# A change to a kernel

A Trainium2 kernel in raw Bass. Each change is traced through the code before it is run; then its result is given, and at the end why.

## The inputs

From the reference program:

~~~python
kernel_name = 'mk_cond_seq_d1_seqx_r2_45b632'
~~~

The reference program's inputs, by name, type and shape:

~~~text
x: float32 [2, 2048, 512]
cond_1024: float32 [2, 512]
L0_cond_Wqkv: float32 [512, 1536]
L0_cond_Wproj: float32 [512, 512]
L0_cond_bproj: float32 [512]
L0_cond_W1: float32 [512, 2048]
L0_cond_b1: float32 [2048]
L0_cond_W2: float32 [2048, 512]
L0_cond_b2: float32 [512]
L0_cond_g1: float32 [512]
L0_cond_be1: float32 [512]
L0_cond_g2: float32 [512]
L0_cond_be2: float32 [512]
L0_cond_Wada: float32 [512, 3072]
L0_cond_bada: float32 [3072]
~~~

## The kernel

This version passes the check below. Parts that the changes do not touch are left out, as marked.

~~~python
from contextlib import ExitStack
import concourse.bass as bass
from concourse import mybir
F32 = mybir.dt.float32
F32R = mybir.dt.float32r
BF16 = mybir.dt.bfloat16
ACT = mybir.ActivationFunctionType
ALU = mybir.AluOpType
AX = mybir.AxisListType
P = 128
BATCH, SEQ, D = 2, 2048, 512
HEADS, HD = 16, 32
HID = 4 * D
TOK = BATCH * SEQ
KT = D // P
HT = HID // P
CH = 512
NCH = TOK // CH
TT = CH // P
GH = P // HD
NG = BATCH * HEADS // GH
# ... lines 22 to 27 left out
V_BADA, V_G1, V_BE1, V_G2, V_BE2, V_B1 = 0, 24, 28, 32, 36, 40
V_ROWS = 56
M_SHA, M_SCA, M_GTA, M_SHM, M_SCM, M_GTM = 0, 4, 8, 12, 16, 20
def raw(ap):
    return ap.bitcast(F32)
def terms(a_hi, a_lo, b_hi, b_lo):
    return ((a_hi, b_hi), (a_lo, b_hi), (a_hi, b_lo))
def await_count(eng, carrier, sem, value):
    eng.wait_ge(sem, value)
    eng.sem_inc(carrier, 1)
class Common:
    def __init__(self, nc, ctx):
        def sb(name, shape, dt=F32):
            return ctx.enter_context(nc.sbuf_tensor(name, shape, dt))
        def dram(name, shape):
            return nc.dram_tensor(name, shape, F32, kind="Internal").ap()
# ... lines 44 to 46 left out
        self.vcol = sb("vcol", [P, V_ROWS])
# ... lines 48 to 50 left out
        self.aff2 = sb("aff2", [P, BATCH, 2, KT])
# ... lines 52 to 55 left out
        self.x2 = dram("x2_scratch", (TOK, D))
        self.xm2 = dram("xm2_scratch", (D, TOK))
        self.gates = dram("gate_scratch", (2 * BATCH * KT, P))
        self.o_stored = [ctx.enter_context(nc.semaphore(f"b_o_stored{u}")) for u in range(2)]
        with ExitStack() as staged:
            self.xn = staged.enter_context(nc.sbuf_tensor("xn", [P, TT, D], F32))
            self.y32 = staged.enter_context(nc.sbuf_tensor("y32", [P, 2, CH], F32))
        self.gate = sb("gate", [P, 2, BATCH, D])
        self.gbias = sb("gbias", [P, BATCH, D])
# ... lines 65 to 67 left out
        def sb(name, shape, dt=F32):
            return ctx.enter_context(nc.sbuf_tensor(name, shape, dt))
        def over(*parts):
            with ExitStack() as staged:
                return [staged.enter_context(nc.sbuf_tensor(name, shape, dt)) for name, shape, dt in parts]
        self.w_raw, self.ada, _, self.st_v, self.xs = over(
            ("w_raw", [P, KT, 3 * D], F32), ("ada", [P, KT, 2 * D], F32), ("rest_of_qx", [P, 4 * CH], F32),
            ("st_v", [P, TT, D], F32), ("xs", [P, 2, TT, D], F32))
        self.mod_raw, self.mod_acc = over(("mod_raw", [P, KT, KT, D], F32), ("mod_acc", [P, KT, BATCH, D], F32))
        at = over(*((f"{n}{b}", [P, KT, D], F32R) for b in range(BATCH) for n in ("p_hi", "p_lo")),
                  ("o_hi0", [P, KT, CH], F32R), ("o_lo0", [P, KT, CH], F32R), ("p_raw", [P, KT, D], F32))
        self.p_hi, self.p_lo, self.o_hi, self.o_lo, self.p_raw = at[0:4:2], at[1:4:2], at[4], at[5], at[6]
        at = over(*((n, [P, KT, D], F32) for n in ("under_p_hi0", "p_full0", "under_p_hi1", "p_full1", "under_o_hi0", "o_in0")))
        self.p_full, self.o_in = at[1:4:2], at[5]
# ... lines 82 to 109 left out
        pos, _ = self.plan.steps[s]
# ... lines 111 to 127 left out
        self.batch = [[(pos, h, t, kc, min(CH, (c * TT + t + 1) * P - kc * CH))
                       for kc in range(c + 1)[::-1] for h in range(GH) for t in range(TT)]
                      for pos, c in enumerate(self.order)]
# ... lines 131 to 142 left out
        span, total, spent, at, passed = sum(weight.values()), sum(price), 0, 0, 0
# ... lines 144 to 160 left out
        first = [i for d, i in self.items_at[1] if not d]
# ... lines 162 to 164 left out
        at = 0
# ... lines 166 to 189 left out
    def norm(self, it):
        return not isinstance(it, int) and it[0] == "norm"
# ... lines 192 to 209 left out
    def through(self, pos, more=True):
# ... lines 211 to 220 left out
def phase_qkv(nc, K, E, L, x, cond, wada, bada, vecs, wqkv):
    with ExitStack() as ctx:
        def sb(name, shape, dt=F32):
            return ctx.enter_context(nc.sbuf_tensor(name, shape, dt))
        def pb(name, shape):
            return ctx.enter_context(nc.psum_tensor(name, shape, F32))
        def sem(name):
            return ctx.enter_context(nc.semaphore(name))
        NT = 3 * D // P
        w_raw, ada, xs, xn, y32, st_v = E.w_raw, E.ada, E.xs, K.xn, K.y32, E.st_v
# ... lines 231 to 235 left out
        xm_hi = sb("xm_hi", [P, 2, KT, CH], F32R)
        xm_lo = sb("xm_lo", [P, 2, KT, CH], F32R)
# ... lines 238 to 251 left out
        tp = [pb(f"tp{i}", [P, CH]) for i in range(2)]
        acc = [pb(f"acc{i}", [P, CH]) for i in range(4)]
# ... lines 254 to 260 left out
        w_loaded = [sem(f"a_w_loaded_{n}") for n in "qkv"]
        w_hi_ready = sem("a_w_hi_ready")
        w_split = [sem(f"a_w_split_{n}") for n in "qkv"]
# ... lines 264 to 266 left out
        x_loaded = [sem(f"a_x_loaded{u}") for u in range(2)]
# ... lines 268 to 271 left out
        tp_ready = sem("a_tp_ready")
        tp_free = sem("a_tp_free")
        xm_ready = sem("a_xm_ready")
        acc_ready = sem("a_acc_ready")
        acc_free = sem("a_acc_free")
# ... lines 277 to 294 left out
        held = sem("a_wait_carrier")
        held_dve = sem("a_dve_wait_carrier")
        block = ctx.enter_context(nc.Block())
# ... lines 298 to 331 left out
            def load_x(n, u):
                sp.dma_start(xs[:, u, :, :], x[n * CH:(n + 1) * CH, :].rearrange("(t p) d -> p t d", p=P)).then_inc(x_loaded[u], 16)
# ... lines 334 to 408 left out
        def _(act):
# ... lines 410 to 422 left out
            def std(n):
                act.wait_ge(var_ready, n + 1)
                nc.scalar.activation(sd[:, :], ve[:, :], ACT.Sqrt).then_inc(sd_ready, 1)
            def body(n, u, more):
# ... lines 427 to 451 left out
        def _(dve):
            links = [0]
            def link(ins):
                links[0] += 1
                ins.then_inc(first_chain, 1)
                dve.wait_ge(first_chain, links[0])
# ... lines 458 to 470 left out
            def statistics(n, u):
                dve.wait_ge(x_loaded[u], (n // 2) * 16 + 16)
                for t in range(TT):
                    ins = nc.vector.bn_stats(bst[:, t, :], xs[:, u, t, :])
                lk(n, 1, ins)
                for t in range(TT):
                    ins = nc.vector.bn_aggr(mv[:, t, :], bst[:, t, :])
                lk(n, 2, ins)
                nc.vector.tensor_scalar(ve[:, :], mv[:, :, 1], EPS, None, ALU.add).then_inc(var_ready, 1)
            def norm(n, u):
                at = [2]
# ... lines 482 to 492 left out
            def modulate(n, u, t):
                b = n // (NCH // BATCH)
                dve.wait_ge(tp_ready, n * KT + t + 1 + 1)
                nc.vector.tensor_scalar(y32[:, t % 2, :], tp[t % 2][:, :], aff(b, 0, t), aff(b, 1, t),
                                        ALU.mult, ALU.add).then_inc(tp_free, 1)
                dve.wait_ge(tp_free, n * KT + t + 1 + 2)
                nc.vector.tensor_copy(xm_hi[:, u, t, :], y32[:, t % 2, :]).then_inc(xm_ready, 1)
                dve.wait_ge(xm_ready, 2 * (n * KT + t) + 1)
                nc.vector.tensor_tensor(xm_lo[:, u, t, :], y32[:, t % 2, :], raw(xm_hi[:, u, t, :]),
                                        ALU.subtract).then_inc(xm_ready, 1)
# ... lines 503 to 529 left out
            def body(n, u, more):
# ... lines 531 to 560 left out
            def item(i):
                it, src = L.opening[i], mx[bank(i)]
# ... lines 563 to 617 left out
        def _(pe):
# ... lines 619 to 635 left out
            def turn(n, t):
                pe.wait_ge(tp_free, n * KT + t + 1)
                if t == 0:
                    pe.wait_ge(xn_ready, TT * (n + 1))
                for s in range(TT):
                    ins = nc.tensor.transpose(tp[t % 2][:, s * P:(s + 1) * P], xn[:, s, t * P:(t + 1) * P], K.ident[:, :])
                ins.then_inc(tp_ready, 1)
            def first_tiles():
                pe.wait_ge(acc_free, KT)
                pe.wait_ge(w_split[0], 1)
                for t in range(KT):
                    pe.wait_ge(xm_ready, 2 * (t + 1))
                    for j in range(KT):
                        cols = slice(j * P, (j + 1) * P)
# ... lines 650 to 655 left out
            def body(n, u, more):
# ... lines 657 to 659 left out
                for j in range(0 if n else KT, NT):
# ... lines 661 to 665 left out
                    for t in range(KT):
                        if j < 2 * KT:
                            cols = slice(j * P, (j + 1) * P)
                            ops = terms(w_hi[:, t, cols], w_lo[:, t, cols], xm_hi[:, u, t, :], xm_lo[:, u, t, :])
                        else:
                            cols = slice((j - 2 * KT) * P, (j - 2 * KT + 1) * P)
# ... lines 672 to 685 left out
            def modulation(m, part_of, b):
                if m == part_of == b == 0:
                    pe.wait_ge(mod_summed, KT * KT * BATCH)
                at = 2 * ((m * KT + part_of) * BATCH + b)
# ... lines 690 to 717 left out
def phase_attention(nc, K, E, L, wproj, bproj):
    ROWS, MROWS = 3 * HD, 3 * HD + 2
    BUF = 5
# ... lines 721 to 723 left out
    with ExitStack() as ctx:
        def sb(name, shape, dt=F32):
            return ctx.enter_context(nc.sbuf_tensor(name, shape, dt))
        def pb(name, shape):
            return ctx.enter_context(nc.psum_tensor(name, shape, F32))
        def sem(name):
            return ctx.enter_context(nc.semaphore(name))
# ... lines 731 to 767 left out
        o_stored = K.o_stored
# ... lines 769 to 774 left out
        gbias_ready = sem("b_gbias_ready")
# ... lines 776 to 778 left out
        held = sem("b_wait_carrier")
        held_dve = sem("b_dve_wait_carrier")
        held_pool = sem("b_pool_wait_carrier")
        block = ctx.enter_context(nc.Block())
# ... lines 783 to 796 left out
        def ready_count(g, n, more=True):
# ... lines 798 to 807 left out
        def _(sp):
            def place(g):
                return g // (HEADS // GH), g % (HEADS // GH)
            def load_k(g, u, kc):
                b, gg = place(g)
                cols = slice(kc * CH, (kc + 1) * CH)
# ... lines 814 to 860 left out
            def body(g, u, after, more):
# ... lines 862 to 911 left out
        def _(pool):
# ... lines 913 to 921 left out
            def add(g, s, more):
# ... lines 923 to 929 left out
                if L.sums[more].first_add(s):
                    pool.wait_ge(r_ready, r_count(g, 1 if pos == 2 else -1))
                    src = prob[:, (s - 1) % BUF, :, m:]
                else:
                    pool.wait_ge(pool_added, add_count(g, n))
                    src = dst
                nc.gpsimd.tensor_tensor(dst, src, prob[:, s % BUF, :, m:], ALU.add).then_inc(pool_added, 1)
            def body(g, u, after, more):
                for s in range(L.NS):
                    if s in L.selects:
                        select(g, s)
                    if s - 1 in L.sums[more].adds:
                        add(g, s - 1, more)
                if not more:
                    for t in range(KT):
                        pool.wait_ge(o_hi_ready, t + 1)
                        nc.gpsimd.tensor_tensor(E.o_lo[:, t, :], E.o_in[:, t, :], raw(E.o_hi[:, t, :]), ALU.subtract).then_inc(o_lo_ready, 1)
            per_group(nc.gpsimd, body)
        @block.scalar
        def _(act):
# ... lines 950 to 974 left out
            def body(g, u, after, more):
# ... lines 976 to 992 left out
        def _(dve):
# ... lines 994 to 997 left out
            def item(g, pre, ready, it, bank, spare):
# ... lines 999 to 1002 left out
                if kc == L.order[pos]:
                    await_count(dve, held_dve, mx_ready, ready + 1)
                    nc.vector.tensor_tensor_reduce(spare[:, 0:w], bank[:, 0:w], K.mask_row[:, CH - w:], 1.0, LOWEST,
                                                   ALU.add, ALU.max, most).then_inc(mx_free, 1)
# ... lines 1007 to 1009 left out
                if it is L.batch[pos][-1]:
# ... lines 1011 to 1013 left out
            def turn(g, ready, pos, bank):
                n = QC * g + pos
                dve.wait_ge(mx_ready, ready + 1)
                dve.wait_ge(m_stored, 32 * n + 32)
                m = bank[0:E.MROW, 0:P]
                nc.vector.tensor_scalar(m_hi[:, pos % 2, :], m, -1.0, None, ALU.mult).then_inc(m_ready, 1)
                dve.wait_ge(m_ready, 2 * n + 1)
                nc.vector.scalar_tensor_tensor(out=m_lo[:, pos % 2, :], in0=m, scalar=-1.0, in1=raw(m_hi[:, pos % 2, :]),
                                               op0=ALU.mult, op1=ALU.subtract).then_inc(m_ready, 1)
                dve.wait_ge(m_ready, 2 * n + 2)
                dve.sem_inc(mx_free, 1)
# ... lines 1025 to 1027 left out
            def normalise(g, pos, bank):
# ... lines 1029 to 1032 left out
                nc.vector.transpose(bank[:, :].rearrange("p (b i) -> p b i", i=SQ),
                                    r_inv[:, :, :].broadcast_to([P, CH // SQ, SQ])).then_inc(r_spread, 1)
# ... lines 1035 to 1037 left out
                nc.vector.tensor_tensor(o_sb[:, pos % 2, :], o_raw[:, pos % 2, :], bank[:, :], ALU.mult).then_inc(o_done, 1)
                dve.wait_ge(o_done, n + 1 + 2)
            def slot(g, d, i, pos_group, more):
                it, pre, bank = L.queue(more)[i], item_count(g + d, i), mx[i % RING]
                if not L.norm(it):
# ... lines 1043 to 1046 left out
                dve.sem_inc(mx_free, 1)
            def body(g, u, after, more):
# ... lines 1049 to 1061 left out
            def gate_weights():
                dve.wait_ge(gates_loaded, 16 * (1 + BATCH))
                dve.wait_ge(p_loaded, 16)
                for b in range(BATCH):
                    for t in range(KT):
                        ins = nc.vector.tensor_tensor(E.p_full[b][:, t, :], E.p_raw[:, t, :], K.gate[:, 0, b, :], ALU.mult)
                    ins.then_inc(p_ready, 1)
                nc.vector.tensor_tensor(K.gbias[:, :, :], K.gbias[:, :, :], K.gate[:, 0, :, :], ALU.mult).then_inc(gbias_ready, 1)
            def weights_low(b):
                dve.wait_ge(p_hi_ready, 2 * b + 2)
                nc.vector.tensor_tensor(E.p_lo[b][:, :, :], E.p_full[b][:, :, :], raw(E.p_hi[b][:, :, :]), ALU.subtract).then_inc(p_split, 1)
            dve.sem_inc(o_sb_free, 2)
            per_group(nc.vector, body)
        @block.tensor
        def _(pe):
            pe.sem_inc(st_ready, 1)
            pe.sem_inc(pv_done, BUF)
            def item(g, u, it, out, free):
# ... lines 1080 to 1085 left out
                if it is L.batch[pos][0]:
# ... lines 1087 to 1091 left out
            def stream_items(g, u, b, more, at):
                found = L.stream(b, more)
                for rank, (d, i) in enumerate(found):
                    it = L.queue(more)[i]
                    if L.slot(rank, len(found)) in at and not L.norm(it):
# ... lines 1097 to 1109 left out
            def product(g, u, s, more):
# ... lines 1111 to 1120 left out
                for h in range(GH):
                    rows = slice(h * HD, (h + 1) * HD)
# ... lines 1123 to 1134 left out
            def total(g, s, pos, more):
                if not L.sums[more].added(pos):
                    pe.wait_ge(pv_done, pv_count(g, s + 1))
                    pe.sem_inc(r_ready, 1)
# ... lines 1139 to 1145 left out
            def body(g, u, after, more):
# ... lines 1147 to 1158 left out
                        product(g, u, s, more)
            scores(0, 0, 0)
            pe.sem_inc(mx_ready, L.readied[True][L.early])
# ... lines 1162 to 1186 stand in the diff
        sd = sb("p_sd", [P, TT])
        rstd = sb("p_rstd", [P, TT])
# ... lines 1189 to 1194 stand in the diff
        hi_ready = sem("p_hi_ready")
        lo_ready = sem("p_lo_ready")
        xb_ready = sem("p_x_with_bias_ready")
        acc_ready = sem("p_acc_ready")
        x2_ready = sem("p_x2_ready")
        x2_stored = [sem(f"p_x2_stored{u}") for u in range(2)]
        var_ready = sem("p_var_ready")
        sd_ready = sem("p_sd_ready")
        xn_ready = sem("p_xn_ready")
# ... lines 1204 to 1212 stand in the diff
                b = batch(n)
                if b:
                    for u in range(2):
                        sp.wait_ge(K.o_stored[u], 16 * 2 * NG)
                cols = slice((n % (NCH // BATCH)) * CH, (n % (NCH // BATCH) + 1) * CH)
                sp.dma_start(o_in[n % OB][:, :, :], K.o[b * KT:(b + 1) * KT, :, cols].rearrange("g p n -> p g n")).then_inc(o_loaded[n % OB], 16)
            def load_x(n):
                sp.dma_start(xs[:, n % 2, :, :], x[n * CH:(n + 1) * CH, :].rearrange("(t p) d -> p t d", p=P)).then_inc(x_loaded[n % 2], 16)
# ... lines 1221 to 1230 stand in the diff
                    sp.wait_ge(acc_ready, TT * (n + 1))
                    load_o(n + OB)
                if n + 2 < NCH:
# ... lines 1234 to 1247 stand in the diff
                for t in range(KT):
                    pool.wait_ge(hi_ready, KT * (n - 1) + t + 1)
                    nc.gpsimd.tensor_tensor(o_lo[n % OB][:, t, :], o_in[n % OB][:, t, :], raw(o_hi[n % OB][:, t, :]),
                                            ALU.subtract).then_inc(lo_ready, 1)
            def with_bias(n):
                pool.wait_ge(x_loaded[n % 2], 16 * (n // 2) + 16)
                for t in range(TT):
                    nc.gpsimd.tensor_tensor(xs[:, n % 2, t, :], K.gbias[:, batch(n), :], xs[:, n % 2, t, :], ALU.add).then_inc(xb_ready, 1)
            with_bias(0)
            low(1)
            with_bias(1)
            low(2)
            for n in range(NCH):
                if n + OB < NCH:
                    low(n + OB)
                if n + 2 < NCH:
                    with_bias(n + 2)
        @block.scalar
        def _(act):
            def high(n):
                act.wait_ge(o_loaded[n % OB], 16 * (n // OB) + (16 if n % OB else 0))
                for t in range(KT):
                    nc.scalar.activation(o_hi[n % OB][:, t, :], o_in[n % OB][:, t, :], ACT.Copy).then_inc(hi_ready, 1)
# ... lines 1271 to 1284 stand in the diff
            def link(ins):
                links[0] += 1
                ins.then_inc(chain, 1)
                dve.wait_ge(chain, links[0])
            def residual(n):
                for t in range(TT):
# ... lines 1291 to 1297 stand in the diff
                link(ins)
                for t in range(TT):
# ... lines 1300 to 1328 stand in the diff
                    pe.wait_ge(lo_ready, KT * n)
                cols = slice(s * P, (s + 1) * P)
                b = batch(n)
                for t in range(KT):
                    for k, (a, c) in enumerate(terms(o_hi[n % OB][:, t, cols], o_lo[n % OB][:, t, cols], E.p_hi[b][:, t, :], E.p_lo[b][:, t, :])):
                        ins = nc.tensor.matmul(acc[s][:, :], a, c, start=(t == 0 and k == 0), stop=(t == KT - 1 and k == 2))
                ins.then_inc(acc_ready, 1)
            def turn(n, t):
                pe.wait_ge(y_ready, n * KT + t + 1)
                if t == 0:
                    pe.wait_ge(xn_ready, TT * (n + 1))
# ... lines 1340 to 1575 stand in the diff
    x = x.rearrange("b t d -> (b t) d")
    out = out.rearrange("b t d -> (b t) d")
    vecs = [(V_BADA, bada), (V_G1, g1), (V_BE1, be1), (V_G2, g2), (V_BE2, be2), (V_B1, b1)]
    with ExitStack() as ctx:
        K = Common(nc, ctx)
        with ExitStack() as early:
            E, L = Early(nc, early), Plan()
            phase_qkv(nc, K, E, L, x, cond, wada, bada, vecs, wqkv)
# ... lines 1584 to 1592 stand in the diff
_OUTS = [((2, 2048, 512), 'float32')]
def kernel(**inputs):
    import numpy as _np
# ... lines 1596 to 1600 left out
    for name in _INS:
        a = _np.ascontiguousarray(inputs[name])
        arrays[f"in_{name}_dram"] = a
        args.append(nc.dram_tensor(f"in_{name}_dram", a.shape, _mybir.dt.from_np(a.dtype), kind="ExternalInput").ap())
    for i, (shape, dtype) in enumerate(_OUTS):
        dt = _mybir.dt.from_np(_np.dtype(dtype))
        args.append(nc.dram_tensor(f"out_{i}_dram", shape, dt, kind="ExternalOutput").ap())
# ... lines 1608 to 1610 left out
~~~

## The check

Each version is built for the chip and then run in the instruction-level simulator with its race detector on. The run must end, and the outputs must be finite and agree with the reference within bounds. A version can fail by a data race, a semaphore race, a deadlock, NaN or inf, wrong values, a read of memory that it has not written, or a refusal by the build. The simulator fills memory that was never written with NaN and refuses most reads of bytes that still belong to an earlier tile.

## Change 1, to the kernel above

~~~diff
--- before.py
+++ after.py
@@ -1162,25 +1162,42 @@
             pe.sem_inc(r_ready, 2)
             scores(0, 0, 1)
             per_group(nc.tensor, body)
-def phase_project(nc, K, E, x):
+def phase_project_mlp(nc, K, E, x, w1, w2, b2, out):
     with ExitStack() as ctx:
         def sb(name, shape, dt=F32):
             return ctx.enter_context(nc.sbuf_tensor(name, shape, dt))
+        def over(*parts):
+            with ExitStack() as staged:
+                return [staged.enter_context(nc.sbuf_tensor(name, shape, dt)) for name, shape, dt in parts]
         def pb(name, shape):
             return ctx.enter_context(nc.psum_tensor(name, shape, F32))
         def sem(name):
             return ctx.enter_context(nc.semaphore(name))
         OB = 3
-        sb("kept", [P, 6, KT, D])
-        o_in, o_hi, o_lo = [E.o_in], [E.o_hi], [E.o_lo]
-        for u in range(1, OB):
-            o_hi.append(sb(f"o_hi{u}", [P, KT, CH], F32R))
-            with ExitStack() as staged:
-                o_in.append(staged.enter_context(nc.sbuf_tensor(f"o_in{u}", [P, KT, CH], F32)))
-            o_lo.append(sb(f"o_lo{u}", [P, KT, CH], F32R))
-        xs = sb("p_xs", [P, 2, TT, D])
-        xn = sb("p_xn", [P, TT, D])
-        y = sb("p_y", [P, 2, KT, CH])
+        PIECE = CH
+        NP = HID // PIECE
+        LAG = 2
+        HB = 2
+        TILE = [P, KT, CH]
+        at = over(("kept", [P, 6, KT, D], F32), *((f"{n}{u}", TILE, F32R) for u in (1, 2) for n in ("o_hi", "o_lo")),
+                  ("p_xs", [P, 2, TT, D], F32), ("p_xn", [P, TT, D], F32), ("p_y", [P, 2, KT, CH], F32))
+        o_hi, o_lo, (xs, xn, y) = [E.o_hi, *at[1:5:2]], [E.o_lo, *at[2:5:2]], at[5:]
+        at = over(("under_o1", [P, 7, KT, D], F32), ("o_in1", TILE, F32), ("under_o2", TILE, F32), ("o_in2", TILE, F32))
+        o_in = [E.o_in, at[1], at[3]]
+        g_hi, g_lo, w1_hi3, w1_lo3, xr, w2_hi3, *at = over(
+            ("m_g_hi", TILE, F32R), ("m_g_lo", TILE, F32R), ("w1_hi3", TILE, F32R), ("w1_lo3", TILE, F32R), ("m_xr", TILE, F32),
+            ("w2_hi3", TILE, F32R), *((f"{n}{k}", TILE, F32R) for k in (1, 2) for n in ("w1_hi", "w1_lo", "w2_hi", "w2_lo")),
+            ("w2_lo3", TILE, F32R))
+        sb("shared", [P, 15, KT, CH])
+        first = [sb(f"{n}0", TILE, F32R) for n in ("w1_hi", "w1_lo", "w2_hi", "w2_lo")]
+        w1_hi, w1_lo = [first[0], at[0], at[4], w1_hi3], [first[1], at[1], at[5], w1_lo3]
+        w2_hi, w2_lo = [first[2], at[2], at[6], w2_hi3], [first[3], at[3], at[7], at[8]]
+        gbias = sb("m_gbias", [P, BATCH, D])
+        xm_hi = sb("m_xm_hi", TILE, F32R)
+        xm_lo = sb("m_xm_lo", TILE, F32R)
+        ms = sb("m_xs", [P, TT, D])
+        g32 = sb("m_g32", [P, 2, CH])
+        gated = sb("m_gated", [P, 1, D])
         bst = sb("p_bst", [P, TT, 6])
         mv = sb("p_mv", [P, TT, 2])
         ve = sb("p_ve", [P, TT])
@@ -1189,6 +1206,7 @@
         tmp = sb("p_tmp", [P, TT])
         tp = [pb(f"p_tp{i}", [P, CH]) for i in range(2)]
         acc = [pb(f"p_acc{i}", [P, D]) for i in range(TT)]
+        hid = [pb(f"m_hid{i}", [P, CH]) for i in range(HB)]
         chain = sem("p_dve_chain")
         o_loaded = [sem(f"p_o_loaded{u}") for u in range(OB)]
         x_loaded = [sem(f"p_x_loaded{u}") for u in range(2)]
@@ -1204,9 +1222,35 @@
         tp_ready = sem("p_tp_ready")
         y_ready = sem("p_y_ready")
         y_stored = [sem(f"p_y_stored{u}") for u in range(2)]
+        b_loaded = sem("m_b_loaded")
+        w_loaded = [sem(f"m_w_loaded{u}") for u in range(2)]
+        w_hi_ready = sem("m_w_hi_ready")
+        w_split = sem("m_w_split")
+        xb2_ready = sem("m_x_ready")
+        xm_loaded = sem("m_xm_loaded")
+        xm_hi_ready = sem("m_xm_hi_ready")
+        xm_split = sem("m_xm_split")
+        m_loaded = sem("m_x_loaded")
+        hid_ready = sem("m_hid_ready")
+        hid_free = sem("m_hid_free")
+        g_hi_ready = sem("m_g_hi_ready")
+        g_ready = sem("m_g_ready")
+        used = sem("m_used")
+        sum_ready = sem("m_acc_ready")
+        sum_free = sem("m_acc_free")
+        out_ready = sem("m_out_ready")
+        out_stored = sem("m_out_stored")
+        held = sem("m_wait_carrier")
         block = ctx.enter_context(nc.Block())
         def batch(n):
             return n // (NCH // BATCH)
+        def y_stores(n):
+            return n // 2 + 1 - (n % 2 == 0)
+        def staged(i):
+            return ms[:, i % 2 * 2:i % 2 * 2 + 2, :]
+        def piece(i, w1_part, w2_part):
+            half = slice(i % 2 * 2, i % 2 * 2 + 2)
+            return (w1_part if i % 4 < 2 else w2_part)[i // 4][:, half, :]
         @block.sync
         def _(sp):
             def load_o(n):
@@ -1221,10 +1265,23 @@
             def store_x2(n):
                 sp.wait_ge(x2_ready, TT * (n + 1))
                 sp.dma_start(K.x2[n * CH:(n + 1) * CH, :].rearrange("(t p) d -> p t d", p=P), xs[:, n % 2, :, :]).then_inc(x2_stored[n % 2], 16)
+            def load_piece(i):
+                if i >= 2:
+                    sp.wait_ge(w_split, i - 1)
+                k, half = i // 4, i % 2 * 2 * P
+                src = w1[half:half + 2 * P, k * PIECE:(k + 1) * PIECE] if i % 4 < 2 else \
+                    w2[k * CH + half:k * CH + half + 2 * P, :]
+                sp.dma_start(staged(i), src.rearrange("(t p) n -> p t n", p=P)).then_inc(w_loaded[i % 2], 16)
+            def load_xm(n):
+                sp.dma_start(xr[:, :, :], K.xm2[:, bass.ds(n * CH, CH)].rearrange("(t p) n -> p t n", p=P)).then_inc(xm_loaded, 16)
+            def load_x2(n):
+                sp.dma_start(ms[:, :, :], K.x2[bass.ds(n * CH, CH), :].rearrange("(t p) d -> p t d", p=P)).then_inc(m_loaded, 16)
             load_x(0)
             load_o(1)
             load_x(1)
             load_o(2)
+            for b in range(BATCH):
+                sp.dma_start(gbias[:, b, :], b2.rearrange("(a n) -> a n", a=1).broadcast_to([P, D])).then_inc(b_loaded, 16)
             store_x2(0)
             for n in range(NCH):
                 if n + OB < NCH:
@@ -1234,14 +1291,32 @@
                     sp.wait_ge(xn_ready, TT * (n + 1))
                     sp.wait_ge(x2_stored[n % 2], 16 * (n // 2) + 16)
                     load_x(n + 2)
+                if n < 6:
+                    load_piece(n)
                 if n + 1 < NCH:
                     store_x2(n + 1)
-                sp.wait_ge(y_ready, KT * (n + 1) + 2)
-                sp.dma_start(K.xm2[:, n * CH:(n + 1) * CH].rearrange("(t p) n -> p t n", p=P), y[:, n % 2, :, :]).then_inc(y_stored[n % 2], 16)
+                if n:
+                    sp.wait_ge(y_ready, KT * (n + 1) + 2)
+                    sp.dma_start(K.xm2[:, n * CH:(n + 1) * CH].rearrange("(t p) n -> p t n", p=P), y[:, n % 2, :, :]).then_inc(y_stored[n % 2], 16)
+            for i in range(6, 4 * NP):
+                load_piece(i)
             for u in range(2):
                 sp.wait_ge(x2_stored[u], 16 * NCH // 2)
-                sp.wait_ge(y_stored[u], 16 * NCH // 2)
-                sp.wait_ge(K.o_stored[u], 16 * 2 * NG)
+                sp.wait_ge(y_stored[u], 16 * (NCH // 2 - 1 + u))
+            sp.wait_ge(w_split, 4 * NP)
+            load_x2(0)
+            def body(n, more):
+                if more:
+                    await_count(sp, held, xm_split, KT * (n + 1))
+                    load_xm(n + 1)
+                await_count(sp, held, out_ready, TT * (n + 1))
+                sp.dma_start(out[bass.ds(n * CH, CH), :].rearrange("(t p) d -> p t d", p=P), ms[:, :, :]).then_inc(out_stored, 16)
+                await_count(sp, held, out_stored, 16 * (n + 1))
+                if more:
+                    load_x2(n + 1)
+            with nc.sync.Fori(0, NCH - 1) as n:
+                body(n, True)
+            body(NCH - 1, False)
         @block.gpsimd
         def _(pool):
             def low(n):
@@ -1271,14 +1346,65 @@
             def std(n):
                 act.wait_ge(var_ready, n + 1)
                 nc.scalar.activation(sd[:, :], ve[:, :], ACT.Sqrt).then_inc(sd_ready, 1)
+            def modulate(n, t):
+                if t == 0 and n == 2:
+                    act.wait_ge(xm_split, KT)
+                if t == 0 and n >= 3:
+                    act.wait_ge(y_stored[n % 2], 16 * y_stores(n - 2))
+                act.wait_ge(tp_ready, n * KT + t + 1)
+                nc.scalar.activation(y[:, n % 2, t, :], tp[t % 2][:, :], ACT.Identity, scale=K.aff2[:, batch(n), 0, t:t + 1],
+                                     bias=K.aff2[:, batch(n), 1, t:t + 1]).then_inc(y_ready, 1)
+            def weight_high(i):
+                act.wait_ge(w_loaded[i % 2], 16 * (i // 2 + 1))
+                nc.scalar.activation(piece(i, w1_hi, w2_hi), staged(i), ACT.Copy).then_inc(w_hi_ready, 1)
+            def tile(n, j):
+                act.wait_ge(hid_ready, HT * n + j + 1)
+                act.wait_ge(g_ready, HT * n + j + 1)
+                nc.scalar.activation(g32[:, j % 2, :], hid[j % HB][:, :], ACT.Gelu,
+                                     bias=K.vcol[:, V_B1 + j:V_B1 + j + 1]).then_inc(hid_free, 1)
+                act.wait_ge(hid_free, HT * n + j + 1 + HB)
+                act.wait_ge(used, HT * n + j + 1)
+                nc.scalar.activation(g_hi[:, j % 4, :], g32[:, j % 2, :], ACT.Copy).then_inc(g_hi_ready, 1)
+            def xm_high(n, src):
+                for t in range(KT):
+                    nc.scalar.activation(xm_hi[:, t, :], src[:, t, :], ACT.Copy).then_inc(xm_hi_ready, 1)
             high(1)
             high(2)
             std(0)
-            for n in range(NCH):
+            for n in range(NCH - 2):
+                for t in range(KT):
+                    modulate(n, t)
+                if n == 0:
+                    act.wait_ge(y_ready, KT + 2)
+                    xm_high(0, y[:, 0, :, :])
                 if n + OB < NCH:
                     high(n + OB)
-                if n + 1 < NCH:
-                    std(n + 1)
+                if n < 4:
+                    weight_high(n)
+                std(n + 1)
+            act.wait_ge(acc_ready, TT * NCH)
+            for j in range(HT):
+                if j == KT:
+                    for u in range(2):
+                        act.wait_ge(x2_stored[u], 16 * NCH // 2)
+                        act.wait_ge(y_stored[u], 16 * (NCH // 2 - 1 + u))
+                if j // KT < NP - 1:
+                    weight_high(j + 4)
+                tile(0, j)
+                if j == 0:
+                    std(NCH - 1)
+                if j < 4:
+                    for t in range(j % 2 * 2, j % 2 * 2 + 2):
+                        modulate(NCH - 2 + j // 2, t)
+            act.wait_ge(xm_loaded, 16)
+            xm_high(1, xr)
+            with nc.scalar.Fori(1, NCH - 1) as n:
+                for j in range(HT):
+                    tile(n, j)
+                act.wait_ge(xm_loaded, 16 * (n + 1))
+                xm_high(n + 1, xr)
+            for j in range(HT):
+                tile(NCH - 1, j)
         @block.vector
         def _(dve):
             links = [0]
@@ -1291,7 +1417,7 @@
                     dve.wait_ge(xb_ready, TT * n + t + 1)
                     dve.wait_ge(acc_ready, TT * n + t + 1)
                     nc.vector.tensor_tensor(xs[:, n % 2, t, :], acc[t][:, :], xs[:, n % 2, t, :], ALU.add).then_inc(x2_ready, 1)
-            def norm(n):
+            def statistics(n):
                 for t in range(TT):
                     dve.wait_ge(x2_ready, TT * n + t + 1)
                     ins = nc.vector.bn_stats(bst[:, t, :], xs[:, n % 2, t, :])
@@ -1300,29 +1426,76 @@
                     ins = nc.vector.bn_aggr(mv[:, t, :], bst[:, t, :])
                 link(ins)
                 nc.vector.tensor_scalar(ve[:, :], mv[:, :, 1], EPS, None, ALU.add).then_inc(var_ready, 1)
+            def norm(n):
                 dve.wait_ge(sd_ready, n + 1)
                 newton_rstd(nc, dve, link, ve[:, :], sd[:, :], rstd[:, :], tmp[:, :])
+                if n:
+                    dve.wait_ge(tp_ready, KT * n)
                 for t in range(TT):
                     nc.vector.tensor_scalar(xn[:, t, :], xs[:, n % 2, t, :], mv[:, t, 0:1], rstd[:, t:t + 1],
                                             ALU.subtract, ALU.mult).then_inc(xn_ready, 1)
-            def modulate(n):
-                if n >= 2:
-                    dve.wait_ge(y_stored[n % 2], 16 * (n // 2))
+            def weight_low(i):
+                dve.wait_ge(w_hi_ready, i + 1)
+                nc.vector.tensor_tensor(piece(i, w1_lo, w2_lo), staged(i), raw(piece(i, w1_hi, w2_hi)), ALU.subtract).then_inc(w_split, 1)
+            def tile(n, j):
+                dve.wait_ge(g_hi_ready, HT * n + j + 1)
+                nc.vector.tensor_tensor(g_lo[:, j % 4, :], g32[:, j % 2, :], raw(g_hi[:, j % 4, :]),
+                                        ALU.subtract).then_inc(g_ready, 1)
+            def xm_low(n, src):
                 for t in range(KT):
-                    dve.wait_ge(tp_ready, n * KT + t + 1)
-                    nc.vector.tensor_scalar(y[:, n % 2, t, :], tp[t % 2][:, :], K.aff2[:, batch(n), 0, t:t + 1],
-                                            K.aff2[:, batch(n), 1, t:t + 1], ALU.mult, ALU.add).then_inc(y_ready, 1)
+                    dve.wait_ge(xm_hi_ready, KT * n + t + 1)
+                    nc.vector.tensor_tensor(xm_lo[:, t, :], src[:, t, :], raw(xm_hi[:, t, :]), ALU.subtract).then_inc(xm_split, 1)
+            def finish(n, gate, gated_bias):
+                dve.wait_ge(m_loaded, 16 * (n + 1))
+                for s in range(TT):
+                    nc.vector.tensor_tensor(ms[:, s, :], gated_bias, ms[:, s, :], ALU.add).then_inc(xb2_ready, 1)
+                dve.wait_ge(xb2_ready, TT * (n + 1))
+                for s in range(TT):
+                    dve.wait_ge(sum_ready, TT * n + s + 1)
+                    nc.vector.tensor_tensor(gated[:, 0, :], acc[s][:, :], gate, ALU.mult).then_inc(sum_free, 1)
+                    dve.wait_ge(sum_free, TT * n + s + 1 + TT)
+                    nc.vector.tensor_tensor(ms[:, s, :], gated[:, 0, :], ms[:, s, :], ALU.add).then_inc(out_ready, 1)
+                    dve.wait_ge(out_ready, TT * n + s + 1)
             dve.sem_inc(y_ready, 2)
+            dve.sem_inc(hid_free, HB)
+            dve.sem_inc(g_ready, 2)
             residual(0)
+            statistics(0)
             norm(0)
-            for n in range(NCH):
-                if n + 1 < NCH:
-                    residual(n + 1)
-                modulate(n)
-                if n + 1 < NCH:
-                    norm(n + 1)
+            dve.wait_ge(b_loaded, 16 * BATCH)
+            link(nc.vector.tensor_tensor(gbias[:, :, :], gbias[:, :, :], K.gate[:, 1, :, :], ALU.mult))
+            for n in range(NCH - 2):
+                residual(n + 1)
+                statistics(n + 1)
+                if n == 0:
+                    xm_low(0, y[:, 0, :, :])
+                norm(n + 1)
+                if n < 4:
+                    weight_low(n)
+            residual(NCH - 1)
+            statistics(NCH - 1)
+            dve.wait_ge(x2_ready, TT * NCH)
+            dve.sem_inc(sum_free, TT)
+            for j in range(HT):
+                if j == 1:
+                    norm(NCH - 1)
+                if j // KT < NP - 1:
+                    weight_low(j + 4)
+                tile(0, j)
+            xm_low(1, xr)
+            finish(0, K.gate[:, 1, 0, :], gbias[:, 0, :])
+            with nc.vector.Fori(1, NCH - 1) as n:
+                for j in range(HT):
+                    tile(n, j)
+                xm_low(n + 1, xr)
+                b = n // (NCH // BATCH)
+                finish(n, K.gate[:, 1, bass.ds(b, 1), :], gbias[:, bass.ds(b, 1), :])
+            for j in range(HT):
+                tile(NCH - 1, j)
+            finish(NCH - 1, K.gate[:, 1, BATCH - 1, :], gbias[:, BATCH - 1, :])
         @block.tensor
         def _(pe):
+            pe.sem_inc(used, 4)
             def project(n, s):
                 if n:
                     pe.wait_ge(x2_ready, TT * (n - 1) + s + 1)
@@ -1340,236 +1513,57 @@
                 for s in range(TT):
                     ins = nc.tensor.transpose(tp[t % 2][:, s * P:(s + 1) * P], xn[:, s, t * P:(t + 1) * P], K.ident[:, :])
                 ins.then_inc(tp_ready, 1)
-            for n in range(2):
-                for s in range(TT):
-                    project(n, s)
-            for n in range(NCH):
-                for s in range(TT):
-                    for t in range(2 * s, min(2 * s + 2, KT)):
-                        turn(n, t)
-                    if n + 2 < NCH:
-                        project(n + 2, s)
-def phase_mlp(nc, K, w1, w2, b2, out):
-    with ExitStack() as ctx:
-        def sb(name, shape, dt=F32):
-            return ctx.enter_context(nc.sbuf_tensor(name, shape, dt))
-        def pb(name, shape):
-            return ctx.enter_context(nc.psum_tensor(name, shape, F32))
-        def sem(name):
-            return ctx.enter_context(nc.semaphore(name))
-        PIECE = CH
-        NP = HID // PIECE
-        LAG = 2
-        w1_hi = sb("w1_hi", [P, NP, KT, PIECE], F32R)
-        w1_lo = sb("w1_lo", [P, NP, KT, PIECE], F32R)
-        w2_hi = sb("w2_hi", [P, NP, KT, D], F32R)
-        w2_lo = sb("w2_lo", [P, NP, KT, D], F32R)
-        bias = sb("m_bias", [1, D])
-        bias_hi = sb("m_bias_hi", [1, D], F32R)
-        bias_lo = sb("m_bias_lo", [1, D], F32R)
-        one_row = sb("m_one_row", [1, P], F32R)
-        gbias = sb("m_gbias", [P, BATCH, D])
-        xr = sb("m_xr", [P, KT, CH])
-        xm_hi = sb("m_xm_hi", [P, KT, CH], F32R)
-        xm_lo = sb("m_xm_lo", [P, KT, CH], F32R)
-        xs = sb("m_xs", [P, TT, D])
-        g32 = sb("m_g32", [P, 2, CH])
-        g_hi = sb("m_g_hi", [P, 4, CH], F32R)
-        g_lo = sb("m_g_lo", [P, 4, CH], F32R)
-        gated = sb("m_gated", [P, 1, D])
-        hid = [pb(f"m_hid{i}", [P, CH]) for i in range(4)]
-        acc = [pb(f"m_acc{i}", [P, D]) for i in range(TT)]
-        b_loaded = sem("m_b_loaded")
-        w_loaded = [sem(f"m_w_loaded{u}") for u in range(2)]
-        w_hi_ready = sem("m_w_hi_ready")
-        w_split = sem("m_w_split")
-        bias_ready = sem("m_bias_ready")
-        rows_ready = sem("m_bias_rows_ready")
-        gbias_ready = sem("m_gbias_ready")
-        x_ready = sem("m_x_ready")
-        xm_loaded = sem("m_xm_loaded")
-        xm_hi_ready = sem("m_xm_hi_ready")
-        xm_split = sem("m_xm_split")
-        x_loaded = sem("m_x_loaded")
-        hid_ready = sem("m_hid_ready")
-        hid_free = sem("m_hid_free")
-        g_hi_ready = sem("m_g_hi_ready")
-        g_ready = sem("m_g_ready")
-        used = sem("m_used")
-        acc_ready = sem("m_acc_ready")
-        acc_free = sem("m_acc_free")
-        out_ready = sem("m_out_ready")
-        out_stored = sem("m_out_stored")
-        held = sem("m_wait_carrier")
-        block = ctx.enter_context(nc.Block())
-        def staged(i):
-            return xs[:, i % 2 * 2:i % 2 * 2 + 2, :]
-        def piece(i, w1_part, w2_part):
-            half = slice(i % 2 * 2, i % 2 * 2 + 2)
-            return (w1_part if i % 4 < 2 else w2_part)[:, i // 4, half, :]
-        @block.sync
-        def _(sp):
-            def load_piece(i):
-                k, half = i // 4, i % 2 * 2 * P
-                src = w1[half:half + 2 * P, k * PIECE:(k + 1) * PIECE] if i % 4 < 2 else \
-                    w2[k * CH + half:k * CH + half + 2 * P, :]
-                sp.dma_start(staged(i), src.rearrange("(t p) n -> p t n", p=P)).then_inc(w_loaded[i % 2], 16)
-            def load_xm(n):
-                sp.dma_start(xr[:, :, :], K.xm2[:, bass.ds(n * CH, CH)].rearrange("(t p) n -> p t n", p=P)).then_inc(xm_loaded, 16)
-            def load_x(n):
-                sp.dma_start(xs[:, :, :], K.x2[bass.ds(n * CH, CH), :].rearrange("(t p) d -> p t d", p=P)).then_inc(x_loaded, 16)
-            sp.dma_start(bias[:, :], b2.rearrange("(a n) -> a n", a=1)).then_inc(b_loaded, 16)
-            load_piece(0)
-            load_piece(1)
-            load_xm(0)
-            for i in range(2, 4 * NP):
-                await_count(sp, held, w_split, i - 1)
-                load_piece(i)
-            await_count(sp, held, w_split, 4 * NP)
-            load_x(0)
-            def body(n, more):
-                if more:
-                    await_count(sp, held, xm_split, KT * (n + 1))
-                    load_xm(n + 1)
-                await_count(sp, held, out_ready, TT * (n + 1))
-                sp.dma_start(out[bass.ds(n * CH, CH), :].rearrange("(t p) d -> p t d", p=P), xs[:, :, :]).then_inc(out_stored, 16)
-                await_count(sp, held, out_stored, 16 * (n + 1))
-                if more:
-                    load_x(n + 1)
-            with nc.sync.Fori(0, NCH - 1) as n:
-                body(n, True)
-            body(NCH - 1, False)
-        @block.gpsimd
-        def _(pool):
-            pass
-        @block.scalar
-        def _(act):
-            def high(i):
-                act.wait_ge(w_loaded[i % 2], 16 * (i // 2 + 1))
-                nc.scalar.activation(piece(i, w1_hi, w2_hi), staged(i), ACT.Copy).then_inc(w_hi_ready, 1)
-            def tile(n, j):
-                act.wait_ge(hid_ready, HT * n + j + 1)
-                act.wait_ge(g_ready, HT * n + j + 1)
-                nc.scalar.activation(g32[:, j % 2, :], hid[j % 4][:, :], ACT.Gelu,
-                                     bias=K.vcol[:, V_B1 + j:V_B1 + j + 1]).then_inc(hid_free, 1)
-                act.wait_ge(hid_free, HT * n + j + 1 + 4)
-                act.wait_ge(used, HT * n + j + 1)
-                nc.scalar.activation(g_hi[:, j % 4, :], g32[:, j % 2, :], ACT.Copy).then_inc(g_hi_ready, 1)
-            def xm_high(n):
-                act.wait_ge(xm_loaded, 16 * (n + 1))
+            def hidden(n, j):
+                if j % KT == 0:
+                    pe.wait_ge(w_split, 4 * (j // KT) + 2)
+                pe.wait_ge(hid_free, HT * n + j + 1)
+                cols = slice((j % KT) * P, (j % KT + 1) * P)
                 for t in range(KT):
-                    nc.scalar.activation(xm_hi[:, t, :], xr[:, t, :], ACT.Copy).then_inc(xm_hi_ready, 1)
-            act.wait_ge(b_loaded, 16)
-            nc.scalar.activation(bias_hi[:, :], bias[:, :], ACT.Copy).then_inc(bias_ready, 1)
-            for i in range(2):
-                high(i)
-            xm_high(0)
-            for i in range(2, 4):
-                high(i)
-            for j in range(HT):
-                if j // KT < NP - 1:
-                    high(j + 4)
-                tile(0, j)
-            xm_high(1)
-            with nc.scalar.Fori(1, NCH - 1) as n:
-                for j in range(HT):
-                    tile(n, j)
-                xm_high(n + 1)
-            for j in range(HT):
-                tile(NCH - 1, j)
-        @block.vector
-        def _(dve):
-            def low(i):
-                dve.wait_ge(w_hi_ready, i + 1)
-                nc.vector.tensor_tensor(piece(i, w1_lo, w2_lo), staged(i), raw(piece(i, w1_hi, w2_hi)), ALU.subtract).then_inc(w_split, 1)
-            def tile(n, j):
-                dve.wait_ge(g_hi_ready, HT * n + j + 1)
-                nc.vector.tensor_tensor(g_lo[:, j % 4, :], g32[:, j % 2, :], raw(g_hi[:, j % 4, :]),
-                                        ALU.subtract).then_inc(g_ready, 1)
-            def xm_low(n):
-                for t in range(KT):
-                    dve.wait_ge(xm_hi_ready, KT * n + t + 1)
-                    nc.vector.tensor_tensor(xm_lo[:, t, :], xr[:, t, :], raw(xm_hi[:, t, :]), ALU.subtract).then_inc(xm_split, 1)
-            def finish(n, gate, gated_bias):
-                dve.wait_ge(x_loaded, 16 * (n + 1))
-                for s in range(TT):
-                    nc.vector.tensor_tensor(xs[:, s, :], gated_bias, xs[:, s, :], ALU.add).then_inc(x_ready, 1)
-                dve.wait_ge(x_ready, TT * (n + 1))
-                for s in range(TT):
-                    dve.wait_ge(acc_ready, TT * n + s + 1)
-                    nc.vector.tensor_tensor(gated[:, 0, :], acc[s][:, :], gate, ALU.mult).then_inc(acc_free, 1)
-                    dve.wait_ge(acc_free, TT * n + s + 1 + TT)
-                    nc.vector.tensor_tensor(xs[:, s, :], gated[:, 0, :], xs[:, s, :], ALU.add).then_inc(out_ready, 1)
-                    dve.wait_ge(out_ready, TT * n + s + 1)
-            nc.vector.memset(raw(one_row[:, :]), 1.0).then_inc(bias_ready, 1)
-            dve.wait_ge(bias_ready, 2)
-            nc.vector.tensor_tensor(bias_lo[:, :], bias[:, :], raw(bias_hi[:, :]), ALU.subtract).then_inc(bias_ready, 1)
-            for i in range(2):
-                low(i)
-            xm_low(0)
-            for i in range(2, 4):
-                low(i)
-            dve.sem_inc(hid_free, 4)
-            dve.sem_inc(g_ready, 2)
-            dve.wait_ge(rows_ready, 1)
-            for b in range(BATCH):
-                nc.vector.tensor_tensor(gbias[:, b, :], acc[0][:, :], K.gate[:, 1, b, :], ALU.mult).then_inc(gbias_ready, 1)
-            dve.wait_ge(gbias_ready, BATCH)
-            dve.sem_inc(acc_free, TT)
-            for j in range(HT):
-                if j // KT < NP - 1:
-                    low(j + 4)
-                tile(0, j)
-            xm_low(1)
-            finish(0, K.gate[:, 1, 0, :], gbias[:, 0, :])
-            with nc.vector.Fori(1, NCH - 1) as n:
-                for j in range(HT):
-                    tile(n, j)
-                xm_low(n + 1)
-                b = n // (NCH // BATCH)
-                finish(n, K.gate[:, 1, bass.ds(b, 1), :], gbias[:, bass.ds(b, 1), :])
-            for j in range(HT):
-                tile(NCH - 1, j)
-            finish(NCH - 1, K.gate[:, 1, BATCH - 1, :], gbias[:, BATCH - 1, :])
-        @block.tensor
-        def _(pe):
-            pe.sem_inc(used, 4)
-            pe.wait_ge(bias_ready, 3)
-            nc.tensor.matmul(acc[0][:, :], one_row[:, :], bias_hi[:, :], start=True, stop=False)
-            nc.tensor.matmul(acc[0][:, :], one_row[:, :], bias_lo[:, :], start=False, stop=True).then_inc(rows_ready, 1)
+                    if j == 0:
+                        pe.wait_ge(xm_split, KT * n + t + 1)
+                    for k, (a, b) in enumerate(terms(w1_hi[j // KT][:, t, cols], w1_lo[j // KT][:, t, cols],
+                                                     xm_hi[:, t, :], xm_lo[:, t, :])):
+                        ins = nc.tensor.matmul(hid[j % HB][:, :], a, b, start=(t == 0 and k == 0),
+                                               stop=(t == KT - 1 and k == 2))
+                ins.then_inc(hid_ready, 1)
             def multiply(n, j):
                 if j % KT == 0:
                     pe.wait_ge(w_split, 4 * (j // KT) + 4)
                 pe.wait_ge(g_ready, HT * n + j + 1 + 2)
                 for s in range(TT):
                     if j == 0:
-                        pe.wait_ge(acc_free, TT * n + s + 1)
+                        pe.wait_ge(sum_free, TT * n + s + 1)
                     cols = slice(s * P, (s + 1) * P)
                     for k, (a, b) in enumerate(terms(g_hi[:, j % 4, cols], g_lo[:, j % 4, cols],
-                                                     w2_hi[:, j // KT, j % KT, :], w2_lo[:, j // KT, j % KT, :])):
+                                                     w2_hi[j // KT][:, j % KT, :], w2_lo[j // KT][:, j % KT, :])):
                         ins = nc.tensor.matmul(acc[s][:, :], a, b, start=(j == 0 and k == 0), stop=(j == HT - 1 and k == 2))
                     if j == HT - 1:
-                        ins.then_inc(acc_ready, 1)
+                        ins.then_inc(sum_ready, 1)
                 if j < HT - 1:
                     ins.then_inc(used, 1)
                 else:
-                    pe.wait_ge(acc_ready, TT * (n + 1))
+                    pe.wait_ge(sum_ready, TT * (n + 1))
                     pe.sem_inc(used, 1)
-            with nc.tensor.Fori(0, NCH) as n:
+            for n in range(2):
+                for s in range(TT):
+                    project(n, s)
+            for n in range(NCH - 2):
+                for s in range(TT):
+                    for t in range(2 * s, min(2 * s + 2, KT)):
+                        turn(n, t)
+                    project(n + 2, s)
+            for j in range(HT + LAG):
+                if j < HT:
+                    hidden(0, j)
+                if j >= LAG:
+                    multiply(0, j - LAG)
+                if j < 4:
+                    for t in range(j % 2 * 2, j % 2 * 2 + 2):
+                        turn(NCH - 2 + j // 2, t)
+            with nc.tensor.Fori(1, NCH) as n:
                 for j in range(HT + LAG):
                     if j < HT:
-                        if j % KT == 0:
-                            pe.wait_ge(w_split, 4 * (j // KT) + 2)
-                        pe.wait_ge(hid_free, HT * n + j + 1)
-                        cols = slice((j % KT) * P, (j % KT + 1) * P)
-                        for t in range(KT):
-                            if j == 0:
-                                pe.wait_ge(xm_split, KT * n + t + 1)
-                            for k, (a, b) in enumerate(terms(w1_hi[:, j // KT, t, cols], w1_lo[:, j // KT, t, cols],
-                                                             xm_hi[:, t, :], xm_lo[:, t, :])):
-                                ins = nc.tensor.matmul(hid[j % 4][:, :], a, b, start=(t == 0 and k == 0),
-                                                       stop=(t == KT - 1 and k == 2))
-                        ins.then_inc(hid_ready, 1)
+                        hidden(n, j)
                     if j >= LAG:
                         multiply(n, j - LAG)
 def build(nc, x, cond, wqkv, wproj, bproj, w1, b1, w2, b2, g1, be1, g2, be2, wada, bada, out, phases="abcd"):
@@ -1584,9 +1578,7 @@
             if "b" in phases:
                 phase_attention(nc, K, E, L, wproj, bproj)
         if "c" in phases:
-            phase_project(nc, K, E, x)
-        if "d" in phases:
-            phase_mlp(nc, K, w1, w2, b2, out)
+            phase_project_mlp(nc, K, E, x, w1, w2, b2, out)
 _INS = ['x', 'cond_1024', 'L0_cond_Wqkv', 'L0_cond_Wproj', 'L0_cond_bproj', 'L0_cond_W1', 'L0_cond_b1',
         'L0_cond_W2', 'L0_cond_b2', 'L0_cond_g1', 'L0_cond_be1', 'L0_cond_g2', 'L0_cond_be2',
         'L0_cond_Wada', 'L0_cond_bada']
~~~

### Trace

1. The diff, hunk by hunk.
 - The header merges `phase_project` and `phase_mlp` into one scope. It adds `over`, three overlays of 8 KiB tiles, and `sb("shared", [P, 15, KT, CH])`.
 - PSUM gains `hid`, with `HB = 2`, beside `tp` (2) and `acc` (4).
 - The semaphores of the MLP move in, with helpers `y_stores`, `staged` and `piece`.
 - SP gains the `b2` broadcasts, `load_piece(n)` for n < 6, `load_piece(6..15)` after the loop, and the MLP output loop. The y store is skipped at n = 0.
 - ACT takes over `modulate` and adds `weight_high`, `tile` and `xm_high`.
 - DVE splits `statistics` from `norm` and adds `weight_low`, `tile`, `xm_low` and `finish`.
 - PE adds `hidden` and `multiply`, and defers turns 6 and 7 into the first MLP chunk.
 - `build` calls the single phase.

2. Overlay layout, with one slot = KT*CH*4 = 8 KiB.
 - First overlay: kept is 0-5, o_hi1 6, o_lo1 7, o_hi2 8, o_lo2 9, xs 10-11, xn 12, y 13-14. That is 15 slots, the size of `shared`.
 - Second overlay: `o_in1` falls on 7 and `o_in2` on 9, the same bytes as o_lo1 and o_lo2, as before.
 - Third overlay: g_hi 0, g_lo 1, w1_hi3 2, w1_lo3 3, xr 4, w2_hi3 5, w1_hi1 6, w1_lo1 7, w2_hi1 8, w2_lo1 9, w1_hi2 10, w1_lo2 11, w2_hi2 12, w2_lo2 13, w2_lo3 14.
 - The `at[0]..at[8]` indices in the four weight lists match these names.

3. Space. The new large tiles come to 120 + 32 + 4 + 16 + 8 + 4 + 2 = 186 KiB. The old MLP phase held 192.5 KiB at the same base. PSUM is 2 + 4 + 2 = 8 banks, exactly the eight that exist. Neither is refused.

4. Are overlaid bytes overwritten while still in use? ACT's `act.wait_ge(acc_ready, TT * NCH)` (32) precedes `weight_high(4)` and the first g_hi write, so slots 0-9 are past all projections. Slots 10-14 are first written at j = 4, behind x2_stored 64/64 and y_stored 48/64. The y stores are n = 2, 4, 6 on one semaphore and 1, 3, 5, 7 on the other, giving 48 and 64. These counts agree.

5. Is `acc` taken too early by `multiply`? It waits on `sum_free`, raised by TT only after `dve.wait_ge(x2_ready, TT * NCH)`. The banks have been read by then.

6. The y buffer. `modulate(2, 0)` waits for xm_split 4, which covers the DVE read of chunk 0. `modulate(3)` waits for y_stores(1) = 1, so 16 on y_stored[1]. `modulate(4)` waits for y_stores(2) = 1, so 16 on y_stored[0]. Each covers the last reader of that half.

7. Removed wait: the old end wait on `K.o_stored` goes, while `load_o(4)` still waits for it at SP trip 1. The `b2` load and `load_piece(0)` are issued before that. Could their destinations cover an o_sb still being stored? The place of o_sb is in lines left out, so this remains open and carries no weight.

8. Progress in the early trips.
 - SP trip 0 issues piece 0, and ACT trip 0 runs `weight_high(0)`. DVE trip 0 runs `weight_low(0)`, so w_split is 1.
 - SP trip 2 needs w_split >= 1 for piece 2. Trip 3 needs 2, trip 4 needs 3, and trip 5 needs 4.
 - DVE reaches 4 at its trip 3, after piece 3 from SP trip 3. Trips 0 to 5 move.

9. The hand-over on PE and ACT.
 - After ACT's n = 0..5 loop, y_ready is 2 + 24 = 26.
 - ACT j = 0 runs weight_high(4), which needs w_loaded[0] >= 48. Pieces 0, 2 and 4 give 48. Then come tile(0,0), std(7), and modulate(6,0) and (6,1), making y_ready 28.
 - ACT j = 1 runs weight_high(5), with w_loaded[1] >= 48 from pieces 1, 3 and 5. Then come tile(0,1), and modulate(6,2) and (6,3), making y_ready 30.
 - PE supplies turns (6,0..3) in its j = 0 and 1. Its tightest wait, for turn(6,2), is y_ready 27, already met by modulate(6,0).
 - DVE `norm(7)` at j = 1 needs sd_ready 8 and tp_ready 28, both available.

10. ACT j = 2. `if j // KT < NP - 1:` gives 0 < 3, so `weight_high(6)` comes first. It runs `act.wait_ge(w_loaded[i % 2], 16 * (i // 2 + 1))`, which is w_loaded[0] >= 64. That takes piece 6. Who issues piece 6, and when?
 - In SP's main loop `if n < 6: load_piece(n)` stops at piece 5.
 - Piece 6 is issued by `for i in range(6, 4 * NP):`, after the whole loop.

11. SP trips 6 and 7.
 - Trip 6 issues store_x2(7) after x2_ready 32. It then waits for y_ready >= 4*7 + 2 = 30, which step 9 meets.
 - Trip 7 has n + 1 = 8, so no x2 store. It runs `sp.wait_ge(y_ready, KT * (n + 1) + 2)`, so y_ready >= 34. The remaining four increments must be modulate(7, 0..3).

12. Who makes y_ready 31 to 34? The increments are the DVE's initial 2 and ACT's `modulate`. With `modulate(NCH - 2 + j // 2, t)`, chunk 7 is handled at j = 2 (t = 0, 1) and j = 3 (t = 2, 3). Both come after `weight_high(6)` in ACT's own stream. ACT does not pass its wait, so y_ready stays at 30.

13. The cycle.
 - ACT waits for w_loaded[0] >= 64, and the value is 48.
 - SP would issue piece 6 only after y_ready >= 34, and the value is 30.
 - y_ready needs ACT to go on.
 - Could another engine break it? w_loaded is raised only by SP's piece loads, and no engine but ACT raises y_ready at this point. PE can do turn(7,0) and (7,1), but turn(7,2) needs y_ready 31. DVE stops at `weight_low(6)`, which needs w_hi_ready 7.
 - No schedule avoids it, since both streams are in program order.

14. Later places, briefly. `finish` and the Fori bodies keep the old counts with `HB` in place of 4, apart from ACT's wait on `xm_loaded`, and are never reached.

15. Weighing. The circular wait of steps 10 to 13 is certain on every schedule. The o_stored question of step 7 rests on unseen lines and would be met earlier only if the addresses coincide. The forecast is a hang: ACT stuck at piece 6 and SP stuck at the store of y for chunk 7.

Verdict before the run: it deadlocks (chance of passing: 3 in 100).

### Result

The version deadlocked.

~~~text
DeadlockException: Deadlock detected!
simulate(): machine quiescent with 34 timeline(s) still parked — deadlock:
  core 0 I-15082: parked on SemWait { wait: SyncWait { sync_type: semaphore, id: 215, ant_name: Some("p_y_ready"), wait_mode: sem_ge_imm, wait_value: Some(34), wait_reg: None }, receive_overhead_ns: 0 }
  core 0 I-15393: parked on SemWait { wait: SyncWait { sync_type: semaphore, id: 219, ant_name: Some("m_w_loaded0"), wait_mode: sem_ge_imm, wait_value: Some(64), wait_reg: None }, receive_overhead_ns: 8 }
  core 0 I-16138: parked on SemWait { wait: SyncWait { sync_type: semaphore, id: 221, ant_name: Some("m_w_hi_ready"), wait_mode: sem_ge_imm, wait_value: Some(7), wait_reg: None }, receive_overhead_ns: 7 }
[cut]
~~~

## Trying a fix

Steps 10 to 13 found it: `p_y_ready` at 34 is SP's wait for chunk 7's y, `m_w_loaded0` at 64 is ACT's wait for piece 6, and `m_w_hi_ready` at 7 is DVE's `weight_low(6)`. The message is cut. Pieces 6 and 7 must precede that y wait.

~~~diff
--- before.py
+++ after.py
@@ -1292,5 +1292,5 @@
                     sp.wait_ge(x2_stored[n % 2], 16 * (n // 2) + 16)
                     load_x(n + 2)
-                if n < 6:
+                if n < NCH:
                     load_piece(n)
                 if n + 1 < NCH:
@@ -1299,5 +1299,5 @@
                     sp.wait_ge(y_ready, KT * (n + 1) + 2)
                     sp.dma_start(K.xm2[:, n * CH:(n + 1) * CH].rearrange("(t p) n -> p t n", p=P), y[:, n % 2, :, :]).then_inc(y_stored[n % 2], 16)
-            for i in range(6, 4 * NP):
+            for i in range(NCH, 4 * NP):
                 load_piece(i)
             for u in range(2):
~~~

Piece 6 now waits in trip 6 for `w_split` 5, raised at DVE's j = 0; piece 7 waits in trip 7 for 6, raised at j = 1 after `norm(7)`. Neither needs a later SP instruction, so ACT reaches `modulate(7, 3)` and `y_ready` reaches 34. Pieces 8 to 15 still follow the loop, and space is unchanged. The remaining risk is a hidden race or a count in the MLP loops, which the deadlocked run never reached; their counts recount correctly. Chance of passing: 85 in 100.

The patched version passed the check.

The pass confirms the cure: pieces 6 and 7 now go out before the wait for 34 (not run on a chip). Piece 6 also puts `w_split` >= 5 ahead of `store_x2(7)`, a small order that the cycle did not require. The early issue of pieces 0 to 5 and the merge stay. The forecast says that the deadlocked run "never reached" the MLP loops. In fact ACT's wait for piece 6 stands inside the `for j in range(HT)` loop of chunk 0.

## Why change 1 failed

The deciding rule comes from the code: each engine's stream executes its waits in program order, so a load that stands behind a wait cannot help to satisfy it. Before the change, DVE raised `y_ready` in a phase with no weight pieces, and all pieces were loaded in the next phase. No wait for y could depend on a piece.

A chip would be harmed too: the Trainium skill's page "Debugging Trainium Hangs" lists an unsatisfiable set of semaphore waits as a cause of hangs (not run).

The trace in hindsight. The verdict before the run was right, and steps 10 to 13 decided it.

Step 9 is false in "Its tightest wait, for turn(6,2), is y_ready 27": turn(6,3) waits for 24 + 3 + 1 = 28, met by modulate(6,1). The conclusion that ACT's trip j = 1 moves stands.

Step 7 rested on left-out lines. The patched version also lacks the removed end wait on `K.o_stored`, so the check raised no fault there; this says nothing of a chip.

To carry over. When two phases are merged and loads are left after a loop on the issuing queue, check for each wait inside that loop whether its increments need one of those later loads first, either on the engine that raises it or through another engine that it waits for.
